# A change to a kernel

A Trainium2 kernel in raw Bass. Each change is traced through the code before it is run; then its result is given, and at the end why.

## The inputs

From the reference program:

~~~python
kernel_name = 'mk_macaron_d1_jaxref_r8_39ad1c'
~~~

The reference program's inputs, by name, type and shape:

~~~text
L0_attn_x: float32 [2, 1024, 128]
L0_attn_Wq: float32 [128, 128]
L0_attn_Wk: float32 [128, 128]
L0_attn_Wv: float32 [128, 128]
L0_attn_Wb: float32 [128, 4]
L0_attn_qc_w: float32 [128, 4]
L0_attn_kc_w: float32 [128, 4]
L0_attn_vc_w: float32 [128, 4]
L0_attn_fir_s: float32 [4, 32, 3]
L0_attn_fir_l: float32 [4, 32, 31]
L0_attn_gW1: float32 [640, 64]
L0_attn_gb1: float32 [64]
L0_attn_gW2: float32 [64, 4]
L0_attn_gb2: float32 [4]
L0_attn_temp: float32 [4]
L0_attn_eps_floor: float32 [4, 4]
L0_attn_onorm_w: float32 [32]
L0_attn_Wo: float32 [128, 128]
L0_ffn_gate_w: float32 [128, 8]
L0_ffn_gate_b: float32 [8]
L0_ffn_w1: float32 [8, 128, 512]
L0_ffn_b1: float32 [8, 512]
L0_ffn_w2: float32 [8, 512, 128]
L0_ffn_b2: float32 [8, 128]
~~~

## The kernel

This version passes the check below. Parts that the changes do not touch are left out, as marked.

~~~python
from contextlib import ExitStack
import concourse.bass as bass
from concourse import mybir
F32 = mybir.dt.float32
I32 = mybir.dt.int32
ALU = mybir.AluOpType
ACT = mybir.ActivationFunctionType
AX = mybir.AxisListType
P = 128
BANK = 512
LN_EPS = 1e-5
class Steps:
    def __init__(self, sem):
        self.sem, self.n = sem, 0
class Chain:
    def __init__(self, eng, steps):
        self.eng, self.steps, self.sem = eng, steps, steps.sem
# ... lines 18 to 24 left out
    def wait(self):
        self.eng.wait_ge(self.sem, self.n)
    def step(self, ins):
        self.link(ins)
        self.wait()
def moe_ffn(nc, rep, cst, mem, banks, NT, NE, F, lead=None):
    D = P
    FC = F // P
    MAXT = NT + NE - 1
# ... lines 34 to 48 stand in the diff
            return ctx.enter_context(nc.sbuf_tensor(f"{name}_{rep}", shape, dt))
        sems = []
# ... lines 51 to 57 stand in the diff
        rstd = sb("rstd", [P, NT])
        lg = sb("lg", [P, NT, NE])
        ex = sb("ex", [P, NT, NE])
        pb = sb("pb", [P, NT, NE])
# ... lines 62 to 64 left out
        first = sb("first", [P, NT])
        base = sb("base", [P, NC + 1, NE])
# ... lines 67 to 76 left out
        past = sb("past", [P, MAXT, NE])
        jump = sb("jump", [P, MAXT, NE])
        eoff = sb("eoff", [P, MAXT])
        etile = sb("etile", [P, MAXT], I32)
# ... lines 81 to 94 stand in the diff
        shifted, exp_done = sem("shifted"), sem("exp_done")
        onehot_ready = sem("onehot_ready")
        ranks_done, ranks_read = sem("ranks_done"), sem("ranks_read")
        pos_ready = sem("pos_ready")
# ... lines 99 to 105 stand in the diff
        h_psum, h_ready = sem("h_psum"), sem("h_ready")
# ... lines 107 to 126 stand in the diff
            for e in experts:
                r = eng.value_load(padrow[0:1, e:e + 1], min_val=0, max_val=NE * CAP - P)
                eng.dma_start(xsort[bass.ds(r, P), :], pad[:]).then_inc(pads_in, 16)
        with nc.Block() as block:
            @block.sync
# ... lines 132 to 138 stand in the diff
                    lead["store_pad"](sp, pad)
                store_pads(sp, range(0, NE, 2))
                sp.wait_ge(scattered, 16 * NT)
                sp.wait_ge(pads_in, 16 * NE)
# ... lines 143 to 149 stand in the diff
                if rep == 0:
                    lead["load_attn"](sp)
                sp.wait_ge(y_stored, 16 * MAXT)
                if not last:
                    xnext = mem["xnext"].rearrange("(t p) d -> p t d", p=P)
                    for c in range(NC):
                        sp.dma_start(X[:, tiles(c), :], xnext[:, tiles(c), :]).then_inc(mem["x_back"][c], 16)
# ... lines 157 to 163 stand in the diff
                gp.iota(base[:, 0, :], [[CAP, NE]], base=0, channel_multiplier=0, allow_small_or_imprecise_dtypes=True).then_inc(ranks_read, 1)
                if rep == 0:
                    gp.wait_ge(mem["numbered"], 1)
                for c in range(NC):
                    gp.wait_ge(pos_ready, c + 1)
                    for t in range(c * CT, (c + 1) * CT):
                        gp.indirect_dma_start(xsort, bass.IndirectOffsetOnAxis(pos[:, t:t + 1], 0),
                                              xr[:, t, :], None).then_inc(scattered, 16)
# ... lines 172 to 181 stand in the diff
                def turn(c):
                    for t in range(c * CT, (c + 1) * CT):
                        pe.wait_ge(xn_ready, t + 1)
                        if t % CT == 0 and c >= 2:
                            pe.wait_ge(xnT_ready, c - 1)
                        tr = pe.transpose(pT[c % 2][:, t % CT * P:(t % CT + 1) * P], xr[:, t, 0:D], ident[:])
                    tr.then_inc(xnT_psum, 1)
                def logits(c):
                    pe.wait_ge(xnT_ready, c + 1)
                    if c >= 2:
                        pe.wait_ge(shifted, c - 1)
                    if c == 1 and rep == 0:
                        pe.wait_ge(mem["bias_ready"], 2)
                    for t in range(c * CT, (c + 1) * CT):
                        mm = pe.matmul(pGate[c % 2][:, t % CT * NE:(t % CT + 1) * NE], XNT[:, t * P:(t + 1) * P], gw[:], start=True, stop=True)
                    mm.then_inc(gate_done, 1)
                def ranks(c):
                    pe.wait_ge(onehot_ready, c + 1)
                    if c >= 2:
                        pe.wait_ge(ranks_read, c)
                    pe.matmul(pRank[c % 2][:, 0:CT * NE], before[:], onehot[:, tiles(c), :], start=True, stop=False, skip_group_check=True)
                    for k in range(CT):
                        mm = pe.matmul(pRank[c % 2][:, (k + 1) * NE:(CT + 1) * NE], ones[:],
                                       onehot[:, c * CT + k, :].unsqueeze(1).to_broadcast([P, CT - k, NE]),
                                       start=False, stop=(k == CT - 1), skip_group_check=True)
                    mm.then_inc(ranks_done, 1)
# ... lines 208 to 309 stand in the diff
                def shift(c):
                    ve.wait_ge(gate_done, c + 1)
                    if c == 0 and rep == 0:
                        ve.wait_ge(mem["small_in"], 64)
                        ve.wait_ge(mem["consts"], 3)
                    ch.step(ve.tensor_tensor(lg[:, tiles(c), :], pGate[c % 2][:, 0:CT * NE].rearrange("p (t e) -> p t e", e=NE),
                                             gb[:].unsqueeze(1).to_broadcast([P, CT, NE]), ALU.add))
                    ch.step(ve.tensor_reduce(mx[:, tiles(c)], lg[:, tiles(c), :], AX.X, ALU.max))
                    ve.tensor_tensor(lg[:, tiles(c), :], lg[:, tiles(c), :], ebc(mx[:, tiles(c)]), ALU.subtract).then_inc(shifted, 1)
                def choose(c):
                    ve.wait_ge(exp_done, c + 1)
                    part = pb[:, tiles(c), :]
                    ch.step(ve.scalar_tensor_tensor(part, ex[:, tiles(c), :], 1.0, cst["falling"][:].unsqueeze(1).to_broadcast([P, CT, NE]),
                                                    ALU.is_ge, ALU.mult))
                    ch.step(ve.tensor_reduce(first[:, tiles(c)], part, AX.X, ALU.max))
                    ve.tensor_tensor(onehot[:, tiles(c), :], part, ebc(first[:, tiles(c)]), ALU.is_equal).then_inc(onehot_ready, 1)
                    ch.step(ve.tensor_reduce(den[:, tiles(c)], ex[:, tiles(c), :], AX.X, ALU.add))
                    ch.step(ve.reciprocal(den[:, tiles(c)], den[:, tiles(c)]))
                    ve.tensor_scalar(xr[:, tiles(c), D + 1], den[:, tiles(c)], 0.5, None, ALU.mult)
                def place(c):
                    ve.wait_ge(ranks_done, c + 1)
                    ve.wait_ge(ranks_read, c + 1)
                    ve.wait_ge(onehot_ready, c + 1)
                    part = slot[:, tiles(c), :]
                    ch.step(ve.tensor_tensor(part, pRank[c % 2][:, 0:CT * NE].rearrange("p (t e) -> p t e", e=NE),
                                             base[:, c, :].unsqueeze(1).to_broadcast([P, CT, NE]), ALU.add))
                    ve.tensor_tensor(base[:, c + 1, :], pRank[c % 2][:, CT * NE:(CT + 1) * NE], base[:, c, :], ALU.add).then_inc(ranks_read, 1)
# ... lines 337 to 356 stand in the diff
                ve.tensor_copy(padrow[:], base[:, NC, :]).then_inc(padrow_ready, 1)
                ch.step(ve.tensor_tensor(cnt[:], base[:, NC, :], base[:, 0, :], ALU.subtract))
                ch.step(ve.tensor_tensor(over[:], cnt[:].unsqueeze(2).to_broadcast([P, NE, NT]),
                                         cst["tilestart"][:, 0:NT].unsqueeze(1).to_broadcast([P, NE, NT]), ALU.is_gt))
# ... lines 361 to 366 left out
                ch.step(ve.tensor_reduce(row0f[:], jump[:], AX.X, ALU.add))
                ch.step(ve.tensor_tensor(row0f[:], row0f[:], cst["tilestart"][:], ALU.add))
                ch.step(ve.tensor_scalar(row0f[:], row0f[:], float(NE * CAP), None, ALU.min))
                ve.tensor_copy(row0[:], row0f[:]).then_inc(row0_ready, 1)
# ... lines 371 to 415 stand in the diff
def moments(ve, X, mem, ch, first, end, arrived=None):
    stats, mv = mem["stats"], mem["mv"]
    for n in range(first, end):
        if arrived is not None and n % 4 == 0:
            ve.wait_ge(arrived[n // 4], 16)
        bs = ve.bn_stats(stats[:, n, :], X[:, n, :])
    ch.step(bs)
    for n in range(first, end):
        ag = ve.bn_aggr(mv[:, n, :], stats[:, n, :])
    ch.step(ag)
def attn_project(nc, cst, mem, banks, B, L, NH, done):
    NT, NG, TB = B * L // P, B * L // BANK, 4
    DK = P // NH
    X, XN, XNT = mem["X"], mem["XN"], mem["XNT"]
    QT, KT, KBT, K, KB, V, VB, VP = (mem[n] for n in ("QT", "KT", "KBT", "K", "KB", "V", "VB", "VP"))
    ident = cst["ident"]
    TAPS, PAD, SHIFT = cst["convw"].shape[2], VP.shape[2] - L, 32
    with ExitStack() as ctx:
        def sb(name, shape, dt=F32):
            return ctx.enter_context(nc.sbuf_tensor(f"a_{name}", shape, dt))
        def sem(name):
            return ctx.enter_context(nc.semaphore(f"a_{name}"))
        vare, rstd = sb("vare", [P, NT]), sb("rstd", [P, NT])
# ... lines 439 to 448 left out
        var_ready, std_ready, xn_ready = sem("var_ready"), sem("std_ready"), sem("xn_ready")
# ... lines 450 to 466 left out
        with nc.Block() as block:
            @block.tensor
            def _(pe):
                for t in range(NT):
# ... lines 471 to 473 left out
                    tr = pe.transpose(banks[t // TB % 2][:, t % TB * P:(t % TB + 1) * P], XN[:, t, :], ident[:])
                    if t % TB == TB - 1:
                        tr.then_inc(xnT_psum, 1)
# ... lines 477 to 485 left out
                for t in range(NT):
                    mm = pe.matmul(banks[7][:, t * NH:(t + 1) * NH], XNT[:, t * P:(t + 1) * P], cst["wb"][:], start=True, stop=True)
                mm.then_inc(beta_psum, 1)
                def raw(w):
                    for g in range(NG):
# ... lines 491 to 493 left out
                        else:
                            pe.wait_ge((q_ready, k_ready)[w], g * BANK // L + 1)
                        if i >= 4:
                            pe.wait_ge(raw_taken, i - 3)
                        for t in range(TB):
# ... lines 499 to 504 left out
                            tr = pe.transpose(raw_ring[i % 4][:, t * P:(t + 1) * P], src, ident[:])
                        tr.then_inc(raw_psum, 1)
                for c in range(NG):
                    pe.wait_ge(proj_taken, NG + c + 1)
                    for k in range(TAPS - 1, -1, -1):
                        back = TAPS - 1 - k
                        skip = back if c * BANK % L == 0 else 0
                        mm = pe.matmul(ring[c][:, skip:], cst["wvk"][:, k, :], XNT[:, c * BANK + skip - back:(c + 1) * BANK - back],
# ... lines 513 to 521 left out
                for w, src in enumerate((Q, K, KB)):
                    pe.wait_ge(*((norm_ready, w + 1) if w < 2 else (kb_ready, 1)))
                    for g in range(NG):
# ... lines 525 to 527 left out
                        for t in range(TB):
                            tr = pe.transpose(ring[i % 4][:, t * P:(t + 1) * P], src[:, g * TB + t, :], ident[:])
# ... lines 530 to 565 left out
                def root(w):
                    act.wait_ge(ss_ready, w + 1)
                    act.activation(rn[:, w, :, :], ss[:, w, :, :], ACT.Sqrt).then_inc(rn_ready, 1)
# ... lines 569 to 595 left out
                ve.tensor_scalar(vare[:], mem["mv"][:, :, 1], LN_EPS, None, ALU.add).then_inc(var_ready, 1)
# ... lines 597 to 599 left out
                    ve.tensor_scalar(XN[:, n, :], X[:, n, :], mem["mv"][:, n, 0:1], rstd[:, n:n + 1],
                                     ALU.subtract, ALU.mult).then_inc(xn_ready, 1)
# ... lines 602 to 642 left out
    NT, TB, DK = B * L // P, 4, P // NH
    CT = P // C
# ... lines 645 to 656 left out
        def sb(name, shape, dt=F32):
            return ctx.enter_context(nc.sbuf_tensor(f"d_{name}", shape, dt))
        def sem(name):
            return ctx.enter_context(nc.semaphore(f"d_{name}"))
# ... lines 661 to 976 left out
                    ve.tensor_tensor(SB[:, b, :], banks[2 + b][:, 0:P], cst["blk"][:], ALU.mult).then_inc(s_ready, 1)
# ... lines 978 to 991 left out
    NT, NG, TB, DK = B * L // P, B * L // BANK, 4, P // NH
    NB, NP = 4, NH // 2
    X, XNT, V, VP, FS, FL, FLt, DEL = (mem[n] for n in ("X", "XNT", "V", "VP", "FS", "FL", "FLt", "DEL"))
    PAD = VP.shape[2] - L
    R = 2 * NB * NH
    ident = cst["ident"]
    with ExitStack() as ctx:
        def sb(name, shape, dt=F32):
            return ctx.enter_context(nc.sbuf_tensor(f"m_{name}", shape, dt))
        def sem(name):
            return ctx.enter_context(nc.semaphore(f"m_{name}"))
# ... lines 1003 to 1037 left out
        def tiles(c):
            return slice(c * TB, (c + 1) * TB)
# ... lines 1040 to 1094 left out
                def logits(c):
                    pe.wait_ge(gelu_ready, (c + 1) * NP)
                    if c >= 1:
                        pe.wait_ge(logit_read, c)
                    for t in range(TB):
                        for hp in range(NP):
                            o = t * NH * NB + hp * 2 * NB
                            mm = pe.matmul(banks[3][:, o:o + 2 * NB], G[:, c % 2, hp, t * P:(t + 1) * P], cst["w2bd"][:], start=True, stop=True)
                    mm.then_inc(logit_psum, 1)
# ... lines 1104 to 1152 left out
                def gelu(c):
                    if c >= 2:
                        act.wait_ge(logit_psum, c - 1)
                    for hp in range(NP):
                        i = c * NP + hp
                        act.wait_ge(gate_psum, i + 1)
                        act.activation(G[:, c % 2, hp, :], banks[4 + i % 4][:], ACT.Gelu, bias=cst["gb1"][:, 0:1]).then_inc(gelu_ready, 1)
                def exp(c):
                    act.wait_ge(shifted, c + 1)
                    act.activation(ex[:, tiles(c), :, :], lg[:, tiles(c), :, :], ACT.Exp).then_inc(exp_done, 1)
# ... lines 1163 to 1167 left out
                def root(c):
                    act.wait_ge(os_ready, c + 1)
                    act.activation(ro[:, tiles(c), :], os_[:, tiles(c), :], ACT.Sqrt).then_inc(ro_ready, 1)
# ... lines 1171 to 1244 left out
                def logits(c):
                    l = lg[:, tiles(c), :, :].rearrange("p t h b -> p (t h) b")
                    m = mx[:, tiles(c), :].rearrange("p t h -> p (t h)")
                    ve.wait_ge(logit_psum, c + 1)
                    ve.tensor_tensor(l, banks[3][:, 0:TB * NH * NB].rearrange("p (r b) -> p r b", b=NB),
                                     cst["gb2"][:].unsqueeze(1).to_broadcast(flat), ALU.add).then_inc(logit_read, 1)
                    ve.wait_ge(logit_read, c + 1)
                    ch.step(ve.tensor_tensor(lg[:, tiles(c), :, :], lg[:, tiles(c), :, :],
                                             cst["rtemp"][:].unsqueeze(1).unsqueeze(3).to_broadcast([P, TB, NH, NB]), ALU.mult))
                    ch.step(ve.tensor_reduce(m, l, AX.X, ALU.max))
                    ve.tensor_tensor(l, l, by_row(m), ALU.subtract).then_inc(shifted, 1)
# ... lines 1256 to 1310 left out
def attn_consts(nc, stack, cst, a, banks, NH, bias_ready):
    C, DK, NB, NP = 32, P // NH, 4, NH // 2
    HID = P
    U_ = a["L0_attn_gW1"].shape[1]
    def sb(name, shape, dt=F32):
        return stack.enter_context(nc.sbuf_tensor(f"c_{name}", shape, dt))
    def sem(name):
        return stack.enter_context(nc.semaphore(f"c_{name}"))
    wm, wr, wx = (sb(n, [P, NB, NP, P]) for n in ("wm", "wr", "wx"))
# ... lines 1320 to 1323 left out
    SPAN = cst["firT"].shape[2]
    firp = sb("firp", [P, SPAN])
    firt = sb("firt", [SPAN, P])
    slide = sb("slide", [SPAN, 5 * SPAN])
    fir_in, firp_psum, firp_taken = sem("fir_in"), sem("firp_psum"), sem("firp_taken")
    tap_psum, tap_taken = sem("tap_psum"), sem("tap_taken")
    wv_scaled, wv_taken = sem("wv_scaled"), sem("wv_taken")
    slide_ready = sem("slide_ready")
    zeroed, loaded, step, masks, ps = sem("zeroed"), sem("loaded"), sem("step"), sem("masks"), sem("ps")
    wbr = cst["wbr"]
    NLOAD = [0]
    def load(sp):
        def ld(dst, src):
            sp.dma_start(dst, src).then_inc(loaded, 16)
# ... lines 1338 to 1353 left out
        sp.wait_ge(zeroed, 6)
# ... lines 1355 to 1362 left out
    def make_masks(gp):
        n = [0]
        def sel_(dst, src, op, base, pattern, cm, last=False):
            gp.wait_ge(step, n[0])
            gp.affine_select(out=dst, in_=src, compare_op=op, fill=0.0, base=base, pattern=pattern,
                             channel_multiplier=cm).then_inc(step, 1)
# ... lines 1369 to 1398 left out
        gp.tensor_copy(full[:, 1, :], cst["ident"][:]).then_inc(masks, 1)
    def make_slide(gp):
        gp.memset(slide[:], 0.0).then_inc(slide_ready, 1)
        gp.wait_ge(slide_ready, 1)
        for k in (1, 3):
            cp = gp.tensor_copy(slide[:, k * SPAN + 1:(k + 1) * SPAN + 1], cst["ident"][0:SPAN, 0:SPAN])
        cp.then_inc(slide_ready, 1)
    def clear_taps(gp):
        gp.memset(firp[:], 0.0).then_inc(zeroed, 1)
# ... lines 1408 to 1430 stand in the diff
    def zero(gp):
        for z in (wm, wr, wx, wbr, cst["w2bd"]):
            gp.memset(z[:], 0.0).then_inc(zeroed, 1)
    def finish(ve):
        ch = Chain(ve, cst["dve_steps"])
# ... lines 1436 to 1442 stand in the diff
        ve.reciprocal(cst["rtemp"][:], cst["rtemp"][:])
        ve.tensor_scalar(cst["floor"][:], cst["floor"][:], 1e-7, 0.1, ALU.max, ALU.min)
        ve.tensor_scalar(cst["wo"][:], cst["wo"][:], onrep[:, 0:1], None, ALU.mult)
# ... lines 1446 to 1454 stand in the diff
            w = (wr, wx)[i // NB]
            mm = pe.matmul(banks[0][0:8 * NH, 0:NP * P], sel[:, i, :, :].rearrange("p b h -> p (b h)"),
                           w[:, i % NB, :, :].rearrange("p n u -> p (n u)"), start=(i == 0), stop=(i == 7))
        mm.then_inc(ps, 1)
        pe.wait_ge(wv_scaled, 1)
# ... lines 1460 to 1465 stand in the diff
            sc = act.activation(wvs[:, k, :], banks[1][:, 0:P], ACT.Copy, scale=cst["convw"][:, 2, k:k + 1])
        sc.then_inc(wv_scaled, 1)
        act.wait_ge(ps, 3)
# ... lines 1469 to 1474 stand in the diff
    B, L, D = x.shape
    NT = B * L // P
    NE, _, F = a["L0_ffn_w1"].shape
    FC = F // P
    MAXT = NT + NE - 1
    NH = a["L0_attn_Wb"].shape[1]
    with ExitStack() as ctx:
        def sb(name, shape, dt=F32):
            return ctx.enter_context(nc.sbuf_tensor(name, shape, dt))
        def sem(name):
            return ctx.enter_context(nc.semaphore(name))
        banks = [ctx.enter_context(nc.psum_tensor(f"bank{i}", [P, BANK], F32)) for i in range(8)]
        WIDE, CAP = 2 * D + 2, NT * P + P
        xr = sb("xr", [P, NT, WIDE])
        X = xr[:, :, D + 2:WIDE]
        XN = xr[:, :, 0:D]
        XNT = sb("XNT", [P, NT * P])
        b1T = sb("b1T", [P, NE, FC])
        b2bc = sb("b2bc", [P, NE, D])
        cst = {
            "dve_steps": Steps(sem("dve_step")),
            "ident": sb("ident", [P, P]), "before": sb("before", [P, P]), "ones": sb("ones", [P, P]),
            "gw": sb("gw", [P, NE]), "gb": sb("gb", [P, NE]),
            "falling": sb("falling", [P, NE]), "tilestart": sb("tilestart", [P, MAXT]), "tileno": sb("tileno", [P, MAXT]),
            "blk": sb("blk", [P, P]), "mmask": sb("mmask", [P, P]),
# ... lines 1500 to 1507 left out
        xnext = nc.dram_tensor("xnext", (NT * P, D), F32, kind="Internal").ap()
        ST, ms = sb("ST", [P, NT, 2, 4, NH]), sb("ms", [P, NT, 4, NH])
        mem = {"ST": ST, "ms": ms, "stats": sb("stats", [P, NT, 6]), "mv": sb("mv", [P, NT, 2]), "X": X, "xr": xr, "XN": XN, "XNT": XNT, "b1T": b1T, "b2bc": b2bc, "a": a,
               "xsort": xsort, "xnext": xnext}
        small_in, pool_step, consts, bias_psum = (sem(n) for n in ("small_in", "pool_step", "consts", "bias_psum"))
        x_in, x_back = ([sem(f"{n}{c}") for c in range(4)] for n in ("x_in", "x_back"))
        pad_stored = sem("pad_stored")
        mem["pad_stored"], mem["numbered"], mem["bias_ready"] = pad_stored, sem("numbered"), sem("bias_ready")
        start = ctx.enter_context(ExitStack())
        b2rows = start.enter_context(nc.sbuf_tensor("b2rows", [NE, D], F32))
        b1rows = start.enter_context(nc.sbuf_tensor("b1rows", [NE * FC, P], F32))
        load, zero, make_masks, make_slide, products, take_products, finish, clear_taps, load_taps, taps, take_taps = \
# ... lines 1520 to 1522 left out
        def load_x(sp):
            for c in range(4):
                sp.dma_start(X[:, 4 * c:4 * c + 4, :], x.rearrange("b (n p) d -> p (b n) d", p=P)[:, 4 * c:4 * c + 4, :]).then_inc(x_in[c], 16)
        def store_pad(sp, pad):
            sp.dma_start(xsort[NE * CAP:NE * CAP + P, :], pad[:]).then_inc(pad_stored, 16)
        def lead_scalar(act):
            act.dma_start(cst["gw"][:], a["L0_ffn_gate_w"]).then_inc(small_in, 16)
            act.dma_start(cst["gb"][:], a["L0_ffn_gate_b"].partition_broadcast(P)).then_inc(small_in, 16)
            act.dma_start(b1rows[:], a["L0_ffn_b1"].rearrange("e (j f) -> (e j) f", f=P)).then_inc(small_in, 16)
            act.dma_start(b2rows[:], a["L0_ffn_b2"]).then_inc(small_in, 16)
            load_taps(act)
            act.wait_ge(bias_psum, 1)
            act.activation(b1T[:].rearrange("p e j -> p (e j)"), banks[7][:, 0:NE * FC], ACT.Copy).then_inc(mem["bias_ready"], 1)
            act.wait_ge(bias_psum, 2)
            for k in range(2):
                act.activation(b2bc[:, 4 * k:4 * k + 4, :], banks[5 + k][:].rearrange("p (e d) -> p e d", d=D), ACT.Copy).then_inc(mem["bias_ready"], 1)
        def lead_gpsimd(gp):
            gp.memset(cst["ident"][:], 0.0).then_inc(pool_step, 1)
            clear_taps(gp)
            gp.memset(cst["ones"][:], 1.0).then_inc(pool_step, 1)
            gp.iota(cst["falling"][:], [[-1, NE]], base=NE, channel_multiplier=0, allow_small_or_imprecise_dtypes=True)
            gp.iota(cst["tilestart"][:], [[P, MAXT]], base=0, channel_multiplier=0, allow_small_or_imprecise_dtypes=True)
            gp.iota(cst["tileno"][:], [[1, MAXT]], base=0, channel_multiplier=0, allow_small_or_imprecise_dtypes=True).then_inc(consts, 1)
            gp.wait_ge(pool_step, 2)
            gp.affine_select(out=cst["ident"][:], in_=cst["ident"][:], compare_op=ALU.not_equal, fill=1.0,
# ... lines 1548 to 1554 stand in the diff
        def turn_bias(pe):
            pe.wait_ge(consts, 3)
            pe.wait_ge(small_in, 64)
            pe.transpose(banks[7][:, 0:NE * FC], b1rows[:], cst["ident"][0:NE * FC, 0:NE * FC]).then_inc(bias_psum, 1)
            for e in range(NE):
                mm = pe.matmul(banks[5 + e // 4][:, e % 4 * D:(e % 4 + 1) * D], cst["ident"][0:NE, e:e + 1].to_broadcast([NE, P]), b2rows[:],
                               start=True, stop=True)
            mm.then_inc(bias_psum, 1)
        lead = {"load_x": load_x, "store_pad": store_pad, "load_attn": load, "scalar": lead_scalar, "gpsimd": lead_gpsimd, "turn_bias": turn_bias,
                "make_masks": make_masks, "taps": taps, "take_taps": take_taps, "products": products, "take_products": take_products, "finish": finish}
        done = moe_ffn(nc, 0, cst, mem, banks, NT, NE, F, lead)
        start.close()
        with ExitStack() as attn:
            PAD = 32
            def ab(name, shape):
                mem[name] = attn.enter_context(nc.sbuf_tensor(name, shape, F32))
# ... lines 1571 to 1575 left out
            with ExitStack() as delta:
                def db(name, shape):
                    mem[name] = delta.enter_context(nc.sbuf_tensor(name, shape, F32))
# ... lines 1579 to 1604 left out
~~~

## The check

Each version is built for the chip and then run in the instruction-level simulator with its race detector on. The run must end, and the outputs must be finite and agree with the reference within bounds. A version can fail by a data race, a semaphore race, a deadlock, NaN or inf, wrong values, a read of memory that it has not written, or a refusal by the build. The simulator fills memory that was never written with NaN and refuses most reads of bytes that still belong to an earlier tile. The race detector takes semaphore waits and drains, with what follows from them, as order. Queue order serves between TensorE's matmuls and transposes, except in the row-tile case below; on another engine it does not order a compute instruction's write after an earlier compute instruction's read, whatever the distance. It also counts as data races, when nothing orders them, two engines on one PSUM bank and 32-partition quadrant, reads included; two matmuls from different row tiles of one tiling mode into one bank and quadrant; and two Pool instructions in which different Q7 cores both read or both write the same 16 partitions, the cores being counted from each operand's start partition. A wait on an engine's compute instruction covers its earlier compute instructions. Most reads of SBUF or PSUM bytes last written under another tensor's name are refused, padding included.

## Change 1, to the kernel above

~~~diff
--- before.py
+++ after.py
@@ -34,15 +34,13 @@
     CAP = NT * P + P
     CT = 4
     NC = NT // CT
-    groups = [(g, min(4, MAXT - g)) for g in range(0, MAXT, 4)]
+    LOADS = [(g, min(2, MAXT - g)) for g in range(0, MAXT, 2)]
     X, xr, b1T, b2bc, a = mem["X"], mem["xr"], mem["b1T"], mem["b2bc"], mem["a"]
     XNT = mem["XNT"]
     xsort = mem["xsort"]
     last = rep == 1
     WIDE = 2 * D + 2
     NB = 4
-    FIRST = 2
-    HEAD = MAXT % NB + NB
     ident, before, ones, gw, gb = cst["ident"], cst["before"], cst["ones"], cst["gw"], cst["gb"]
     with ExitStack() as ctx:
         def sb(name, shape, dt=F32):
@@ -51,7 +49,7 @@
         def sem(name):
             sems.append(nc.alloc_semaphore(name=f"{name}_{rep}"))
             return sems[-1]
-        W1 = sb("W1", [P, NE, F])
+        W1 = sb("W1", [P, NE, F + FC])
         W2 = sb("W2", [P, NE, FC, D])
         weights_in = sem("weights_in")
         vare = sb("vare", [P, NT])
@@ -81,14 +79,12 @@
         row0f = sb("row0f", [P, MAXT])
         row0 = sb("row0", [P, MAXT], I32)
         xs = sb("xs", [P, MAXT, WIDE])
-        row = sb("row", [P, MAXT], I32)
         pad = sb("pad", [P, WIDE])
         xT = sb("xT", [P, MAXT, P])
-        b1s = sb("b1s", [P, NB, FC])
-        w1s = sb("w1s", [P, NB, F])
+        w1s = sb("w1s", [P, NB, F + FC])
         hT = sb("hT", [P, 2, FC, P])
         Y = sb("Y", [P, MAXT, D])
-        var_ready, std_ready = sem("var_ready"), sem("std_ready")
+        var_ready, std_ready, b1_ready = sem("var_ready"), sem("std_ready"), sem("b1_ready")
         xn_ready = sem("xn_ready")
         xnT_psum, xnT_ready = sem("xnT_psum"), sem("xnT_ready")
         gate_done = sem("gate_done")
@@ -99,7 +95,7 @@
         padrow_ready, pads_in = sem("padrow_ready"), sem("pads_in")
         row0_ready, etile_ready = sem("row0_ready"), sem("etile_ready")
         scattered, pad_made = sem("scattered"), sem("pad_made")
-        x_loaded = [sem(f"x_loaded{c}") for c in range(len(groups))]
+        x_loaded = [sem(f"x_loaded{c}") for c in range(len(LOADS))]
         xT_psum, xT_ready = sem("xT_psum"), sem("xT_ready")
         staged = sem("staged")
         base_ready = sem("base_ready")
@@ -107,20 +103,11 @@
         y_psum, y_ready, y_stored = sem("y_psum"), sem("y_ready"), sem("y_stored")
         pT, pGate, pRank = banks[0:2], (banks[2], banks[5]), banks[3:5]
         pX, pH, pY = banks[0:2], banks[2:4], banks[4:6]
+        mv = mem["mv"]
         def tiles(c):
             return slice(c * CT, (c + 1) * CT)
-        def each_tile(eng, body):
-            for t in range(HEAD):
-                body(t, t % NB)
-            with eng.Fori(HEAD, MAXT - 2 * NB + 1, NB) as i:
-                for k in range(NB):
-                    body(i + k, (HEAD + k) % NB)
-            for t in range(MAXT - NB, MAXT):
-                body(t, t % NB)
-        def before_tile(t, n):
-            return isinstance(t, int) and t < n
-        def exists(t):
-            return not isinstance(t, int) or t < MAXT
+        def row(t):
+            return xs[:, t, D:D + 1].bitcast(I32)
         def store_pads(eng, experts):
             eng.wait_ge(pad_made, 1)
             eng.wait_ge(padrow_ready, 1)
@@ -132,7 +119,7 @@
             def _(sp):
                 if rep == 0:
                     lead["load_x"](sp)
-                sp.dma_start(W1[:], a["L0_ffn_w1"].rearrange("e d f -> d e f")).then_inc(weights_in, 16)
+                sp.dma_start(W1[:, :, 0:F], a["L0_ffn_w1"].rearrange("e d f -> d e f")).then_inc(weights_in, 16)
                 sp.dma_start(W2[:], a["L0_ffn_w2"].rearrange("e (j f) d -> f e j d", f=P)).then_inc(weights_in, 16)
                 if rep == 0:
                     sp.wait_ge(pad_made, 1)
@@ -143,7 +130,7 @@
                 sp.wait_ge(row0_ready, 1)
                 if rep == 0:
                     sp.wait_ge(mem["pad_stored"], 16)
-                for c, (g, n) in enumerate(groups):
+                for c, (g, n) in enumerate(LOADS):
                     for t in range(g, g + n):
                         r = sp.value_load(row0[0:1, t:t + 1], min_val=0, max_val=NE * CAP)
                         sp.dma_start(xs[:, t, :], xsort[bass.ds(r, P), :]).then_inc(x_loaded[c], 16)
@@ -157,7 +144,7 @@
             @block.gpsimd
             def _(gp):
                 gp.memset(pad[:, 0:D], 0.0)
-                gp.memset(pad[:, D:D + 1], float(NT * P))
+                gp.memset(pad[:, D:D + 1].bitcast(I32), NT * P)
                 gp.memset(pad[:, D + 1:WIDE], 0.0).then_inc(pad_made, 1)
                 if rep == 0:
                     lead["gpsimd"](gp)
@@ -172,10 +159,8 @@
                 if rep == 0:
                     lead["make_masks"](gp)
                 for t in range(MAXT):
-                    if t % 4 == 0:
-                        gp.wait_ge(xT_ready, t // 4 + 1)
                     gp.wait_ge(y_ready, t + 1)
-                    gp.indirect_dma_start(mem["out"] if last else mem["xnext"], bass.IndirectOffsetOnAxis(row[:, t:t + 1], 0), Y[:, t, :], None,
+                    gp.indirect_dma_start(mem["out"] if last else mem["xnext"], bass.IndirectOffsetOnAxis(row(t), 0), Y[:, t, :], None,
                                           bounds_check=NT * P - 1, oob_is_err=False).then_inc(y_stored, 16)
             @block.tensor
             def _(pe):
@@ -208,102 +193,114 @@
                 if rep == 0:
                     lead["turn_bias"](pe)
                 turn(0)
+                logits(0)
                 turn(1)
-                logits(0)
+                ranks(0)
+                logits(1)
                 turn(2)
-                logits(1)
-                ranks(0)
+                ranks(1)
+                logits(2)
                 turn(3)
-                logits(2)
-                ranks(1)
+                ranks(2)
                 logits(3)
-                ranks(2)
                 ranks(3)
                 if rep == 0:
-                    lead["taps"](pe)
+                    lead["taps"](pe, 0, 5)
                 pe.wait_ge(etile_ready, 1)
                 pe.wait_ge(weights_in, 32)
-                def sorted_group(c):
-                    g, n = groups[c]
-                    pe.wait_ge(x_loaded[c], 16 * n)
-                    if c >= 2:
-                        pe.wait_ge(xT_ready, c - 1)
-                    for t in range(n):
-                        tr = pe.transpose(pX[c % 2][:, t * P:(t + 1) * P], xs[:, g + t, 0:D], ident[:])
-                    tr.then_inc(xT_psum, 1)
-                def up(t, s):
-                    if isinstance(t, int):
-                        pe.wait_ge(xT_ready, min(t // 4 + 1, len(groups)) if t < HEAD else len(groups))
-                    if not before_tile(t, 2):
-                        pe.wait_ge(h_ready, FC * t - FC)
+                def turn_rows(t):
+                    pe.wait_ge(x_loaded[t // 2], 16 * LOADS[t // 2][1])
+                    if t >= 2:
+                        pe.wait_ge(xT_ready, t - 1)
+                    pe.transpose(pX[t % 2][:, 0:P], xs[:, t, 0:D], ident[:]).then_inc(xT_psum, 1)
+                def up(t):
+                    pe.wait_ge(xT_ready, t + 1)
+                    if t >= 2:
+                        pe.wait_ge(h_ready, FC * (t - 1))
                     pe.wait_ge(staged, t + 1)
                     for j in range(FC):
-                        mm = pe.matmul(pH[s % 2][:, j * P:(j + 1) * P], w1s[:, s, j * P:(j + 1) * P],
-                                       xT[:, bass.ds(t, 1), :], start=True, stop=True)
+                        mm = pe.matmul(pH[t % 2][:, j * P:(j + 1) * P], w1s[:, t % NB, j * P:(j + 1) * P], xT[:, t, :], start=True, stop=True)
                     mm.then_inc(h_psum, 1)
-                def tile_products(t, s):
-                    if isinstance(t, int) and FIRST + t < len(groups):
-                        sorted_group(FIRST + t)
-                    if exists(t + 1):
-                        up(t + 1, (s + 1) % NB)
-                    e = pe.value_load(etile[0:1, bass.ds(t, 1)], min_val=0, max_val=NE - 1)
-                    pe.wait_ge(h_ready, FC * t + FC)
-                    if not before_tile(t, 2):
+                def down(t):
+                    e = pe.value_load(etile[0:1, t:t + 1], min_val=0, max_val=NE - 1)
+                    pe.wait_ge(h_ready, FC * (t + 1))
+                    if t >= 2:
                         pe.wait_ge(y_ready, t - 1)
                     for j in range(FC):
-                        mm = pe.matmul(pY[s % 2][:, 0:D], hT[:, s % 2, j, :], W2[:, bass.ds(e, 1), j, :],
+                        mm = pe.matmul(pY[t % 2][:, 0:D], hT[:, t % 2, j, :], W2[:, bass.ds(e, 1), j, :],
                                        start=(j == 0), stop=(j == FC - 1))
                     mm.then_inc(y_psum, 1)
-                for c in range(FIRST):
-                    sorted_group(c)
-                up(0, 0)
-                each_tile(pe, tile_products)
+                turn_rows(0)
+                turn_rows(1)
+                up(0)
+                for t in range(MAXT):
+                    if t + 2 < MAXT:
+                        turn_rows(t + 2)
+                    if t + 1 < MAXT:
+                        up(t + 1)
+                    down(t)
                 if rep == 0:
                     lead["products"](pe)
             @block.scalar
             def _(act):
                 if rep == 0:
                     lead["scalar"](act)
-                act.wait_ge(var_ready, 1)
-                act.activation(rstd[:], vare[:], ACT.Sqrt).then_inc(std_ready, 1)
+                act.activation(W1[:, :, F:F + FC], b1T[:], ACT.Copy).then_inc(b1_ready, 1)
+                def root(c):
+                    act.wait_ge(var_ready, c + 1)
+                    act.activation(rstd[:, tiles(c)], vare[:, tiles(c)], ACT.Sqrt).then_inc(std_ready, 1)
                 def copy_turned(c):
                     act.wait_ge(xnT_psum, c + 1)
                     act.activation(XNT[:, c * BANK:(c + 1) * BANK], pT[c % 2][:], ACT.Copy).then_inc(xnT_ready, 1)
                 def exp(c):
                     act.wait_ge(shifted, c + 1)
                     act.activation(ex[:, tiles(c), :], lg[:, tiles(c), :], ACT.Exp).then_inc(exp_done, 1)
+                root(0)
                 copy_turned(0)
+                root(1)
+                exp(0)
                 copy_turned(1)
-                exp(0)
+                root(2)
+                exp(1)
                 copy_turned(2)
-                exp(1)
+                root(3)
+                exp(2)
                 copy_turned(3)
-                exp(2)
                 exp(3)
                 store_pads(act, range(1, NE, 2))
                 if rep == 0:
-                    lead["take_taps"](act)
-                def gelu(t, s):
+                    lead["take_taps"](act, 0, 5)
+                def copy_rows(t):
+                    act.wait_ge(xT_psum, t + 1)
+                    act.activation(xT[:, t, :], pX[t % 2][:, 0:P], ACT.Copy).then_inc(xT_ready, 1)
+                def gelu(t):
                     act.wait_ge(h_psum, t + 1)
-                    if not before_tile(t, 2):
+                    if t >= 2:
                         act.wait_ge(y_psum, t - 1)
                     for j in range(FC):
-                        act.activation(hT[:, s % 2, j, :], pH[s % 2][:, j * P:(j + 1) * P], ACT.Gelu,
-                                       bias=b1s[:, s, j:j + 1]).then_inc(h_ready, 1)
-                each_tile(act, gelu)
+                        act.activation(hT[:, t % 2, j, :], pH[t % 2][:, j * P:(j + 1) * P], ACT.Gelu,
+                                       bias=w1s[:, t % NB, F + j:F + j + 1]).then_inc(h_ready, 1)
+                copy_rows(0)
+                copy_rows(1)
+                for t in range(MAXT):
+                    gelu(t)
+                    if t + 2 < MAXT:
+                        copy_rows(t + 2)
                 if rep == 0:
                     lead["take_products"](act)
             @block.vector
             def _(ve):
                 ch = Chain(ve, cst["dve_steps"])
-                moments(ve, X, mem, ch, 0 if rep == 0 else NT - 4, NT, mem["x_in"] if rep == 0 else None)
-                ve.tensor_scalar(vare[:], mem["mv"][:, :, 1], LN_EPS, None, ALU.add).then_inc(var_ready, 1)
                 ve.memset(zero[:], 0.0)
-                ve.wait_ge(std_ready, 1)
-                ch.step(ve.reciprocal(rstd[:], rstd[:]))
+                def variance(c):
+                    if rep == 0 or c == NC - 1:
+                        moments(ve, X, mem, ch, c * CT, (c + 1) * CT, mem["x_in"] if rep == 0 else None)
+                    ve.tensor_scalar(vare[:, tiles(c)], mv[:, tiles(c), 1], LN_EPS, None, ALU.add).then_inc(var_ready, 1)
                 def normalise(c):
+                    ve.wait_ge(std_ready, c + 1)
+                    ch.step(ve.reciprocal(rstd[:, tiles(c)], rstd[:, tiles(c)]))
                     for t in range(c * CT, (c + 1) * CT):
-                        ve.tensor_scalar(xr[:, t, 0:D], X[:, t, :], mem["mv"][:, t, 0:1], rstd[:, t:t + 1],
+                        ve.tensor_scalar(xr[:, t, 0:D], X[:, t, :], mv[:, t, 0:1], rstd[:, t:t + 1],
                                          ALU.subtract, ALU.mult).then_inc(xn_ready, 1)
                 def ebc(ap):
                     return ap.unsqueeze(2).to_broadcast([P, CT, NE])
@@ -337,20 +334,24 @@
                     ch.step(ve.tensor_tensor(part, part, onehot[:, tiles(c), :], ALU.mult))
                     ch.step(ve.tensor_reduce(posf[:, tiles(c)], part, AX.X, ALU.add))
                     ve.tensor_copy(pos[:, tiles(c)], posf[:, tiles(c)]).then_inc(pos_ready, 1)
+                variance(0)
                 normalise(0)
+                variance(1)
+                shift(0)
                 normalise(1)
-                shift(0)
+                choose(0)
+                variance(2)
+                place(0)
+                shift(1)
                 normalise(2)
-                choose(0)
-                shift(1)
+                choose(1)
+                variance(3)
+                place(1)
+                shift(2)
                 normalise(3)
-                place(0)
-                choose(1)
-                shift(2)
-                place(1)
                 choose(2)
+                place(2)
                 shift(3)
-                place(2)
                 choose(3)
                 place(3)
                 ve.wait_ge(ranks_read, NC + 1)
@@ -371,45 +372,38 @@
                 ch.step(ve.tensor_reduce(eoff[:], past[:], AX.X, ALU.add))
                 ch.step(ve.tensor_scalar(eoff[:], eoff[:], float(NE - 1), None, ALU.min))
                 ve.tensor_copy(etile[:], eoff[:]).then_inc(etile_ready, 1)
-                def stage(t, s):
-                    e = ve.value_load(etile[0:1, bass.ds(t, 1)], min_val=0, max_val=NE - 1)
-                    if not before_tile(t, NB):
+                experts = {}
+                def stage(t):
+                    experts[t] = ve.value_load(etile[0:1, t:t + 1], min_val=0, max_val=NE - 1)
+                    if t >= NB:
                         ve.wait_ge(h_psum, t - NB + 1)
-                        ve.wait_ge(h_ready, FC * t - FC * (NB - 1))
-                    ve.tensor_copy(b1s[:, s, :], b1T[:, bass.ds(e, 1), :])
-                    ve.tensor_copy(w1s[:, s, :], W1[:, bass.ds(e, 1), :]).then_inc(staged, 1)
+                        ve.wait_ge(h_ready, FC * (t - NB + 1))
+                    ve.tensor_copy(w1s[:, t % NB, :], W1[:, bass.ds(experts[t], 1), :]).then_inc(staged, 1)
                 def base_rows(t):
-                    e = ve.value_load(etile[0:1, bass.ds(t, 1)], min_val=0, max_val=NE - 1)
-                    ve.scalar_tensor_tensor(xs[:, bass.ds(t, 1), D + 2:WIDE], b2bc[:, bass.ds(e, 1), :], xs[:, bass.ds(t, 1), D + 1:D + 2],
-                                            xs[:, bass.ds(t, 1), D + 2:WIDE], ALU.mult, ALU.add).then_inc(base_ready, 1)
-                def take_y(t, s):
+                    ve.wait_ge(x_loaded[t // 2], 16 * LOADS[t // 2][1])
+                    ve.scalar_tensor_tensor(xs[:, t, D + 2:WIDE], b2bc[:, bass.ds(experts[t], 1), :], xs[:, t, D + 1:D + 2],
+                                            xs[:, t, D + 2:WIDE], ALU.mult, ALU.add).then_inc(base_ready, 1)
+                def take_y(t):
                     ve.wait_ge(y_psum, t + 1)
                     ve.wait_ge(base_ready, t + 1)
-                    ve.scalar_tensor_tensor(Y[:, bass.ds(t, 1), :], pY[s % 2][:, 0:D], xs[:, bass.ds(t, 1), D + 1:D + 2],
-                                            xs[:, bass.ds(t, 1), D + 2:WIDE], ALU.mult, ALU.add).then_inc(y_ready, 1)
-                def take_group(c):
-                    g, n = groups[c]
-                    ve.wait_ge(xT_psum, c + 1)
-                    ve.tensor_copy(row[:, g:g + n], xs[:, g:g + n, D])
-                    ve.tensor_copy(xT[:, g:g + n, :], pX[c % 2][:, 0:n * P].rearrange("p (t q) -> p t q", q=P)).then_inc(xT_ready, 1)
-                def around(t, s):
-                    if isinstance(t, int) and FIRST + t < len(groups):
-                        take_group(FIRST + t)
-                    if exists(t + NB - 1):
-                        stage(t + NB - 1, (s + NB - 1) % NB)
-                    base_rows(t)
-                    if not before_tile(t, 1):
-                        take_y(t - 1, (s + NB - 1) % NB)
+                    ve.scalar_tensor_tensor(Y[:, t, :], pY[t % 2][:, 0:D], xs[:, t, D + 1:D + 2],
+                                            xs[:, t, D + 2:WIDE], ALU.mult, ALU.add).then_inc(y_ready, 1)
                 ve.wait_ge(etile_ready, 1)
                 ve.wait_ge(weights_in, 32)
+                ve.wait_ge(b1_ready, 1)
                 if rep == 0:
                     ve.wait_ge(mem["bias_ready"], 3)
                 for t in range(NB - 1):
-                    stage(t, t)
-                for c in range(FIRST):
-                    take_group(c)
-                each_tile(ve, around)
-                take_y(MAXT - 1, (MAXT - 1) % NB)
+                    stage(t)
+                base_rows(0)
+                for t in range(MAXT):
+                    if t + NB - 1 < MAXT:
+                        stage(t + NB - 1)
+                    if t + 1 < MAXT:
+                        base_rows(t + 1)
+                    if t > 0:
+                        take_y(t - 1)
+                take_y(MAXT - 1)
                 if rep == 0:
                     lead["finish"](ve)
         return sems
@@ -1408,23 +1402,25 @@
     def load_taps(act):
         act.wait_ge(zeroed, 1)
         act.dma_start(firp[:, 0:a["L0_attn_fir_l"].shape[2]], a["L0_attn_fir_l"].rearrange("h d k -> (h d) k")).then_inc(fir_in, 16)
-    def taps(pe):
+    def taps(pe, first, end):
         pe.wait_ge(bias_ready, 3)
-        pe.wait_ge(slide_ready, 2)
-        pe.wait_ge(fir_in, 16)
-        pe.transpose(banks[6][0:SPAN, 0:P], firp[:], cst["ident"][:]).then_inc(firp_psum, 1)
-        pe.wait_ge(firp_taken, 1)
-        for q in range(SPAN // 4):
+        if first == 0:
+            pe.wait_ge(slide_ready, 2)
+            pe.wait_ge(fir_in, 16)
+            pe.transpose(banks[6][0:SPAN, 0:P], firp[:], cst["ident"][:]).then_inc(firp_psum, 1)
+            pe.wait_ge(firp_taken, 1)
+        for q in range(first, end):
             if q >= 2:
                 pe.wait_ge(tap_taken, q - 1)
             for k in range(4):
                 t = 4 * q + k
                 mm = pe.matmul(banks[6 + q % 2][:, k * P:(k + 1) * P], slide[:, SPAN - 1 - t:5 * SPAN - 1 - t], firt[:], start=True, stop=True)
             mm.then_inc(tap_psum, 1)
-    def take_taps(act):
-        act.wait_ge(firp_psum, 1)
-        act.activation(firt[:], banks[6][0:SPAN, 0:P], ACT.Copy).then_inc(firp_taken, 1)
-        for q in range(SPAN // 4):
+    def take_taps(act, first, end):
+        if first == 0:
+            act.wait_ge(firp_psum, 1)
+            act.activation(firt[:], banks[6][0:SPAN, 0:P], ACT.Copy).then_inc(firp_taken, 1)
+        for q in range(first, end):
             act.wait_ge(tap_psum, q + 1)
             act.activation(cst["firT"][:, :, 4 * q:4 * q + 4].rearrange("p c t -> p t c"), banks[6 + q % 2][:].rearrange("p (t c) -> p t c", c=P),
                            ACT.Copy).then_inc(tap_taken, 1)
@@ -1436,7 +1432,7 @@
         ve.wait_ge(ps, 1)
         for i in range(2):
             w = wbr[:].rearrange("p b n u -> p (b n u)")[:, i * BANK:(i + 1) * BANK]
-            ve.scalar_tensor_tensor(w, banks[6 + i][:], 1.0 / DK, w, ALU.mult, ALU.add)
+            ve.scalar_tensor_tensor(w, banks[2 + i][:], 1.0 / DK, w, ALU.mult, ALU.add)
         for i, dst in enumerate((cst["t2mask"], cst["istack"])):
             ve.tensor_reduce(dst[:], full[:, i, :].rearrange("p (b c) -> p c b", c=C), AX.X, ALU.add)
         ch.step(ve.tensor_scalar(cst["rtemp"][:], cst["rtemp"][:], 0.2, 10.0, ALU.max, ALU.min))
@@ -1446,9 +1442,8 @@
     def products(pe):
         pe.wait_ge(masks, 1)
         pe.wait_ge(loaded, NLOAD[0])
-        pe.wait_ge(tap_taken, SPAN // 4)
         for i in range(2):
-            mm = pe.matmul(banks[6 + i][:], cst["blk"][:], wm[:].rearrange("p b n u -> p (b n u)")[:, i * BANK:(i + 1) * BANK], start=True, stop=True)
+            mm = pe.matmul(banks[2 + i][:], cst["blk"][:], wm[:].rearrange("p b n u -> p (b n u)")[:, i * BANK:(i + 1) * BANK], start=True, stop=True)
         mm.then_inc(ps, 1)
         pe.transpose(banks[1][:, 0:P], cst["wqkv"][:, 2, :], cst["ident"][:]).then_inc(ps, 1)
         for i in range(8):
@@ -1460,6 +1455,7 @@
         for k in range(4):
             tr = pe.transpose(banks[1][:, k * P:(k + 1) * P], wvs[:, k, :], cst["ident"][:])
         tr.then_inc(ps, 1)
+        taps(pe, 5, SPAN // 4)
     def take_products(act):
         act.wait_ge(ps, 2)
         for k in range(4):
@@ -1469,6 +1465,7 @@
         act.activation(cst["wst"][:].rearrange("p n u -> p (n u)"), banks[0][0:8 * NH, 0:NP * P], ACT.Copy)
         act.wait_ge(ps, 4)
         act.activation(cst["wvk"][:].rearrange("p k c -> p (k c)"), banks[1][:], ACT.Copy)
+        take_taps(act, 5, SPAN // 4)
     return load, zero, make_masks, make_slide, products, take_products, finish, clear_taps, load_taps, taps, take_taps
 def program(nc, a):
     x, out = a["L0_attn_x"], a["out"]
@@ -1548,7 +1545,7 @@
                              base=0, pattern=[[-1, P]], channel_multiplier=1).then_inc(consts, 1)
             gp.affine_select(out=cst["before"][:], in_=cst["ones"][:], compare_op=ALU.is_gt, fill=0.0,
                              base=0, pattern=[[1, P]], channel_multiplier=-1).then_inc(consts, 1)
-            gp.iota(xr[:, :, D], [[P, NT]], base=0, channel_multiplier=1, allow_small_or_imprecise_dtypes=True).then_inc(mem["numbered"], 1)
+            gp.iota(xr[:, :, D].bitcast(I32), [[P, NT]], base=0, channel_multiplier=1).then_inc(mem["numbered"], 1)
             gp.wait_ge(consts, 3)
             make_slide(gp)
             zero(gp)
~~~

### Trace

1. The hunks, in order.
   - `groups` becomes `LOADS` (pairs of tiles); `FIRST`, `HEAD`, `each_tile`, `before_tile` and `exists` go.
   - `W1` and `w1s` widen to `F + FC`; `b1s` and the `row` buffer go; `b1_ready` is new; `row(t)` is a view of `xs`.
   - The `W1` DMA fills columns 0:F. Column D of `pad` and `xr` becomes int32.
   - Pool's output loop loses its `xT_ready` wait.
   - PE: the gating order changes and the tile loops are unrolled over pX (banks 0, 1), pH (2, 3) and pY (4, 5). `taps` is split at q = 5.
   - ACT: a bias copy into `W1`, `root(c)` per chunk, and `copy_rows` taken over from VE.
   - VE: `variance(c)` per chunk, a new order, and `stage`, `base_rows` and `take_y` unrolled.
   - `products` and `finish` move from banks 6, 7 to banks 2, 3; the later taps follow the products.

2. Gating order, chunk 0. VE runs `variance(0)` (var_ready 1). ACT `root(0)` gives std_ready 1, and `normalise(0)` gives xn_ready 4. PE runs `turn(0)`; ACT `copy_turned(0)` gives xnT_ready 1; `logits(0)` gives gate_done 1. VE has issued `variance(1)` before `shift(0)`, so ACT's `root(1)` (var_ready 2) is met before `exp(0)` waits for shifted 1. `normalise(1)` gives xn_ready 8, PE's `turn(1)` goes, and `choose(0)` feeds `ranks(0)`.

3. Middle and last chunks. `place(0)` takes ranks_done 1 after `variance(2)`. `shift(1)` needs gate_done 2, hence xnT_ready 2, and ACT's `copy_turned(1)` follows `exp(0)`. At the end, `root(3)` needs var_ready 4, issued before `place(1)`. `shift(3)` comes after `place(2)`, which needs ranks_done 3; PE issues `ranks(2)` before `logits(3)`. There is no cycle here.

4. Tile loop slots. `turn_rows(t)` reuses `pX[t % 2]` after xT_ready t - 1, which is `copy_rows(t - 2)`. `up(t)` reuses pH after h_ready FC*(t - 1), all of gelu(t - 2). `down(t)` reuses pY after y_ready t - 1, `take_y(t - 2)`. `gelu(t)` reuses `hT` after y_psum t - 1, `down(t - 2)`. `stage(t)` reuses the slot of t - 4 after h_psum t - 3 and h_ready FC*(t - 3), covering both the weight columns and the bias columns. Each count names the right predecessor.

5. Could the loops deadlock at trip t = 5? VE `stage(8)` needs h_psum 5 and h_ready 5*FC, so gelu(4). That needs y_psum 3, `down(2)`, which needs y_ready 1, `take_y(0)`, done in VE's trip 1. PE's `turn_rows(7)` needs xT_ready 6, `copy_rows(5)`, which ACT issues after gelu(3). The chain runs backwards in t. The last trip has no `turn_rows` or `stage`, and `take_y(MAXT - 1)` follows the loop. Closed.

6. Who writes the row numbers? The iota fills `xr[:, :, D]` as int32 and the scatter carries them into `xsort`; padding carries `NT * P`, which exceeds the bound `NT * P - 1`. `xs` is then read by Pool through `row(t)` after y_ready t + 1. `take_y(t)` follows base_ready t + 1, and `base_rows(t)` waited for all of that pair's x_loaded (32 for a full pair, 16 for a lone last tile). The view has the same 4-byte element size, so the Trainium skill's element-alignment rule holds. VE writes only columns from D + 2 on. The removed `xT_ready` wait belonged to the removed `row` copy.

7. PSUM after the loop. `products` writes banks 2 and 3; their last readers are gelus, and `down(MAXT - 1)` waited h_ready FC*MAXT. Banks 0 and 1 were last read by `copy_rows`, and `up(MAXT - 1)` waited xT_ready MAXT. `finish` reads banks 2 and 3 after ps 1, matching the writer. `taps(5, ...)` starts in bank 7 with tap_taken 4, covering q = 3; the first five were issued by `take_taps(0, 5)`. PE reaches the second part after the products, and ACT after its last product copy. Closed.

8. At the start of the tile loop, bank 0 was last read by `copy_turned(2)`, and `logits(3)` waited xnT_ready 4. Bank 2's gating read precedes etile_ready on VE, which PE awaits. pGate[1] in bank 5 against the bias copy is held by `pe.wait_ge(mem["bias_ready"], 2)`, which is b1T plus the first half of b2bc.

9. The new bias columns. ACT issues `act.activation(W1[:, :, F:F + FC], b1T[:], ACT.Copy).then_inc(b1_ready, 1)`. The DMA writes 0:F, so the two writers are disjoint; VE awaits both `weights_in` 32 and `b1_ready` 1 before `stage(0)`. The write side closes.

10. The read side: who orders `b1T`? In rep 0 `lead_scalar` writes it on ACT: `act.activation(b1T[:]..., banks[7][:, 0:NE * FC], ACT.Copy).then_inc(mem["bias_ready"], 1)`. ACT then does `act.wait_ge(bias_psum, 2)`, two copies into `b2bc`, and the new read. The only wait in between is on PE's second increment.
   Does that PE increment follow from the b1T write? `turn_bias` waits consts 3 and small_in 64, then issues the transpose and the matmuls back to back. It never waits for `bias_ready`, so bias_psum 2 can arrive with the b1T activation incomplete. The two b2bc activations increment `bias_ready`, but ACT does not wait for it. Before the change VE read b1T, after `ve.wait_ge(mem["bias_ready"], 3)`; that wait is on VE and comes too late for the new ACT read.

11. Does ACT's own queue close it? The Trainium skill calls ScalarE a strict FIFO, but on same-engine read-after-write it warns that a stale operand is possible without a semaphore, measured on VectorE and for a ScalarE accumulator result used as the next op's scale. It also records that one intervening VectorE op removed the stale read; it does not state this as an order for ScalarE. The check takes semaphore waits and drains as order and, among compute instructions, grants queue order only to TensorE's matmuls and transposes, except in the row-tile case. Two intervening activations are neither a wait nor a drain, so the b1T write and its read are unordered. In rep 1 the write lies in an earlier block, so rep 0 is where this arises.

12. Other same-engine reads on new lines. `moments` ends in `ch.step(ag)` before `vare`; `normalise` steps its reciprocal; `take_y` waits base_ready; `stage` waits etile_ready. In all of these the program waits on its own engine's result. Only the b1T copy lacks such a wait.

13. The semaphore counts, banks and slots hold. The finding is the ACT copy of `b1T` into `W1`, a read after a write on one engine with no wait. The forecast is a data race on `b1T`. The remaining doubt is whether the detector accepts two intervening ACT instructions as order.

Verdict before the run: it fails with a data race (chance of passing: 25 in 100).

### Result

The version failed with a data race.

~~~text
RaceCondition: Single-core race (core 0)
READ(b1T) without proper synchronization with prior op WRITE(b1T) which is Activation instruction #6, but this READ is only synchronized with Activation instructions through #0.
Prior Instruction I-1999 : ACT Activation wait:S[bias_psum]>=1 out=[dt.float32@b1T_set:[[32, 128], [1, 32]]] in=[dt.float32@bank7_set:[[512, 128], [1, 32]], 0, 1, 0] func=ActivationFunctionType.Copy  update:S[bias_ready]++1
Current Instruction I-2003 : ACT Activation out=[dt.float32@W1_0_set+512:[[4128, 128], [516, 8], [1, 4]]] in=[dt.float32@b1T_set:[[32, 128], [1, 32]], 0, 1, 0] func=ActivationFunctionType.Copy  update:S[b1_ready_0]++1
~~~

## Trying a fix

Step 10 found it: write I-1999 (ACT #6, update bias_ready++1) and read I-2003 (update b1_ready_0++1) meet in b1T; ACT is synchronized with itself only through #0. ACT must await bias_ready before the copy into W1; count 3 takes in all three increments.

~~~diff
--- before.py
+++ after.py
@@ -246,4 +246,5 @@
                 if rep == 0:
                     lead["scalar"](act)
+                    act.wait_ge(mem["bias_ready"], 3)
                 act.activation(W1[:, :, F:F + FC], b1T[:], ACT.Copy).then_inc(b1_ready, 1)
                 def root(c):
~~~

The wait covers the b1T activation and both b2bc activations, so the read in W1's bias copy is ordered. All three increments come from ACT instructions issued before it and need only PE's turn_bias, which heads the PE queue, so no cycle arises and no increment is left uncounted. Rep 1 needs no such wait. The risk is a second fault, hidden so far, in the reordered gating, the int32 row numbers or the reused banks. Chance of passing: 83 in 100.

The patched version passed the check.

The run confirms that ordering ACT's read of `b1T` clears the race and that no second fault was hidden; the patched version was not run on a chip. The patch cures the fault. It orders more than the read needs: ACT's `root(0)` now also stands behind the completion of both `b2bc` copies. A wait for 1 placed right after the `b1T` activation in `lead_scalar` would order the read too; this was not run.

## Why change 1 failed

The deciding rule is the check's own: semaphore waits and drains, with what follows from them, are order, and among compute instructions queue order serves only between TensorE's matmuls and transposes, except in the row-tile case. Before the change VE read `b1T` after `ve.wait_ge(mem["bias_ready"], 3)`; that wait stayed on VE.

Whether a chip would read stale bytes is open: the Trainium skill's vector engine page reports stale same-engine reads between consecutive instructions with no semaphore, while here two activations stand between the write and the read, and no chip run is shown.

The trace in hindsight. Steps 10 and 11 decide the case, and both hold. The doubt in step 13, whether two intervening ACT instructions count as order, is settled for the detector: they do not. The chip remains unsettled.

The patched version leaves the gating order, the tile loops, the int32 row view, the reused banks and the split taps as they were, so its pass agrees in the simulator with what steps 2 to 8 closed.

To carry over. When a read moves to the engine that produced the data, check that something orders the read there: a wait by this engine on the producer's semaphore or on an increment that follows from the write, or a drain; between TensorE instructions, except across row tiles, queue order serves. A wait left on the former reader, or one on another engine's increment that does not follow from the write, does not order it.
